# A change to a kernel

A Trainium2 kernel in raw Bass. Each change is traced through the code before it is run; then its result is given, and at the end why.

## The inputs

From the reference program:

~~~python
kernel_name = 'mk_flamingo_gated_d1_seqx_r8_a8e2fe'
~~~

The reference program's inputs, by name, type and shape:

~~~text
x: float32 [4, 256, 256]
ctx_2048: float32 [4, 256, 256]
g_xattn: float32 [1]
g_ffn: float32 [1]
L0_xattn_ln_w: float32 [256]
L0_xattn_ln_b: float32 [256]
L0_xattn_wq: float32 [2048, 256]
L0_xattn_wq_scale: float32 []
L0_xattn_q_in_scale: float32 [256]
L0_xattn_wqx: float32 [2048, 256]
L0_xattn_wqx_scale: float32 []
L0_xattn_qx_in_scale: float32 [256]
L0_xattn_wk: float32 [1024, 256]
L0_xattn_wk_scale: float32 []
L0_xattn_k_in_scale: float32 [256]
L0_xattn_wv: float32 [1024, 256]
L0_xattn_wv_scale: float32 []
L0_xattn_v_in_scale: float32 [256]
L0_xattn_w_kv_x: float32 [2048, 256]
L0_xattn_qln_w: float32 [128]
L0_xattn_qln_b: float32 [128]
L0_xattn_kln_w: float32 [128]
L0_xattn_kln_b: float32 [128]
L0_xattn_qxln_w: float32 [128]
L0_xattn_qxln_b: float32 [128]
L0_xattn_kxln_w: float32 [128]
L0_xattn_kxln_b: float32 [128]
L0_xattn_wproj: float32 [256, 4096]
L0_xattn_proj_w_scale: float32 []
L0_xattn_proj_in_scale: float32 []
L0_xattn_proj_smooth: float32 [4096]
L0_ffn_gate_w: float32 [64, 256]
L0_ffn_gate_up_proj: float32 [64, 256, 192]
L0_ffn_down_proj: float32 [64, 96, 256]
L0_ffn_shared_gate_w: float32 [192, 256]
L0_ffn_shared_up_w: float32 [192, 256]
L0_ffn_shared_down_w: float32 [256, 192]
~~~

## The kernel

This version passes the check below. Parts that the changes do not touch are left out, as marked.

~~~python
import concourse.bass as bass
from concourse import mybir
from contextlib import ExitStack
def flamingo_kernel(nc: bass.Bass, t: dict, out: bass.AP):
    F32 = mybir.dt.float32
    F32R = mybir.dt.float32r
    BF16 = mybir.dt.bfloat16
    U16 = mybir.dt.uint16
    ALU = mybir.AluOpType
    ACT = mybir.ActivationFunctionType
    AX = mybir.AxisListType
    P = 128
    NB, SEQ, H = t["x"].shape
    D = t["L0_xattn_qln_w"].shape[0]
    G = t["L0_xattn_wk"].shape[0] // D
    HPG = t["L0_xattn_wq"].shape[0] // D // G
    T = NB * SEQ
    NT = T // P
    TPB = SEQ // P
    HC = H // P
    NTYPE = 2
    EPS = 1e-5
    E, _, I2 = t["L0_ffn_gate_up_proj"].shape
    I = I2 // 2
    SI = t["L0_ffn_shared_gate_w"].shape[0]
    K = 6
    CAP = 64
    NPAIR = E // 2
    RING = 4
    XW = H + E + 2
    FP8_MAX = 448.0
    SM_SCALE = float(D) ** -0.5
    assert (NB, SEQ, H, D, G, HPG) == (4, 256, 256, 128, 8, 2)
    SCALARS = ["L0_xattn_wq_scale", "L0_xattn_wk_scale", "L0_xattn_wv_scale", "L0_xattn_wqx_scale",
# ... lines 35 to 37 left out
    with ctx:
        def sb(name, shape, dt=F32, of=attn_mem):
            return of.enter_context(nc.sbuf_tensor(name, shape, dt))
        def sem(name):
            return ctx.enter_context(nc.semaphore(name))
# ... lines 43 to 58 left out
        LNW, LNB, INS, QW, KW, SMO = 0, 2, 4, 12, 16, 20
# ... lines 60 to 93 left out
        proj_ps = attn_mem.enter_context(nc.psum_tensor("proj_ps", [P, 2, 512], F32))
        s_ps = attn_mem.enter_context(nc.psum_tensor("s_ps", [P, 2, TPB, SEQ], F32))
        pT_ps = attn_mem.enter_context(nc.psum_tensor("pT_ps", [P, 2, TPB, SEQ], F32))
        aux_ps = attn_mem.enter_context(nc.psum_tensor("aux_ps", [P, 2, 512], F32))
        attn_mem.close()
        def sm(name, shape, dt=F32):
            return sb(name, shape, dt, of=ctx)
# ... lines 101 to 137 left out
        rows_dram = nc.dram_tensor("rows_dram", [T + 1, XW], F32, kind="Internal").ap()
        out_ps = ctx.enter_context(nc.psum_tensor("out_ps", [P, NT, H], F32))
        work_ps = ctx.enter_context(nc.psum_tensor("work_ps", [P, 4, 512], F32))
# ... lines 141 to 161 left out
        aux_filled = sem("aux_filled")
# ... lines 163 to 167 left out
        smooth_ready = sem("smooth_ready")
# ... lines 169 to 231 left out
        PRO = (["vec"] + [f"h{i}" for i in range(4)] + [f"ctx{i}" for i in range(4)]
               + [f"w{i}" for i in range(4)] + ["Tq", "Tk", "Tqx"])
        NPRO = len(PRO)
        assert NPRO % 2 == 0
        def fills(first, last):
            names = []
            for b in range(NB + last):
                prev, cur, nxt = not (first and b == 0), b < NB, not (last and b >= NB - 1)
                names += [("PVx", b)] * prev
                names += [("Tq", b), ("Tk", b)] * nxt
                names += [("W0", b), ("W1", b)] * (b == 2 and not last)
                names += [("Tqx", b)] * nxt + [("OP", b)] * prev
                names += [("W2", b), ("W3", b)] * (b == 2 and not last)
                names += [("WP0", b), ("WP1", b)] * (b == 0)
                names += [("PVs", b)] * cur
            return names
        FIRST, MID, LAST = fills(True, False), fills(False, False), fills(False, True)
        assert len(FIRST) % 2 == 0 and len(MID) % 2 == 0
        class Fill:
            def __init__(self, start, half, i):
                self.bank, self.filled, self.free = i % 2, start + (i + 1), half + i // 2
                self.drained = self.free + 1
        def pro_fill(name):
            return Fill(0, 0, PRO.index(name))
        def fill(g, kind, name, b, back=0):
            skipped = len(MID) - len(FIRST)
            if kind == "first":
                if back:
                    return pro_fill(name)
                return Fill(NPRO, NPRO // 2, FIRST.index((name, b)))
            names = LAST if kind == "last" and not back else MID
            return Fill(g * len(MID) + (NPRO - skipped), g * (len(MID) // 2) + (NPRO - skipped) // 2,
                        names.index((name, b)) - back * len(MID))
        def fill_before(g, kind, name, b):
            return fill(g, kind, name, b - 1) if b > 0 else fill(g, kind, name, NB - 1, back=1)
        def wait(eng, s, value):
            if not (isinstance(value, int) and value <= 0):
                eng.wait_ge(s, value)
        def steps(g, kind):
            last = kind == "last"
            for b in range(NB + last):
                yield b, not (kind == "first" and b == 0), b < NB, not (last and b >= NB - 1)
        def pair_slots(it, kind):
            for u in range(RING + (kind == "last")):
                yield (it * RING + u, u % RING, not (kind == "first" and u == 0), u < RING,
                       not (kind == "last" and u >= RING - 1))
        NIT = NPAIR // RING
# ... lines 279 to 283 left out
        def _(sp):
            sp.dma_start(x_sb[:, :, :], t["x"].rearrange("b (n p) h -> p (b n) h", p=P)).then_inc(x_loaded, 16)
            sp.wait_ge(rows_clear, 1)
            for name, row in (("L0_xattn_ln_w", 0), ("L0_xattn_ln_b", 2), ("L0_xattn_q_in_scale", 4),
                              ("L0_xattn_k_in_scale", 6), ("L0_xattn_v_in_scale", 8),
# ... lines 289 to 292 left out
                n = t[name].shape[0] // P
                sp.dma_start(vec_rows[row:row + n, :], t[name].rearrange("(r p) -> r p", p=P)).then_inc(vec_loaded, 16)
            for i, name in enumerate(SCALARS):
                sp.dma_start(scal[:, i:i + 1], t[name].partition_broadcast(P)).then_inc(scal_loaded, 16)
            sp.dma_start(ctx_raw, t["ctx_2048"].rearrange("b (n p) h -> p (b n) h", p=P)).then_inc(ctx_loaded, 16)
            def load_w(g):
                for name, n, at, off in w_srcs:
                    sp.dma_start(w_raw[:, at:at + n, :],
                                 t[name][bass.ds(g * (n * D) + off, n * D), :].rearrange("(r p) h -> p r h", p=P)
                                 ).then_inc(w_loaded, 16)
            def load_wp(g):
                for ty in range(NTYPE):
                    sp.dma_start(wp_raw[:, :, ty, :],
                                 t["L0_xattn_wproj"][:, bass.ds(g * (HPG * D) + ty * G * HPG * D, HPG * D)]
                                 .rearrange("(o p) d -> p o d", p=P)).then_inc(wp_loaded, 16)
            def load_pair(i, u):
                sp.dma_start(w_up[:, u, :, :, :].rearrange("p e c j -> p (e c) j"),
                             t["L0_ffn_gate_up_proj"][bass.ds(i * 2, 2), :, :].rearrange("e (c p) j -> p (e c) j", p=P)
                             ).then_inc(wx_loaded[u], 16)
                sp.dma_start(w_down[:, u, :, :],
                             t["L0_ffn_down_proj"][bass.ds(i * 2, 2), :, :].rearrange("e i h -> i e h")
                             ).then_inc(wx_loaded[u], 16)
            load_w(0)
            load_wp(0)
            sp.dma_start(gate_raw[:, :], t["L0_ffn_gate_w"]).then_inc(raw_loaded, 16)
            for i, name in enumerate(("L0_ffn_shared_gate_w", "L0_ffn_shared_up_w")):
                sp.dma_start(shared_raw[:, 2 * i:2 * i + 2, :], t[name].rearrange("(a p) h -> p a h", a=2)
# ... lines 320 to 322 left out
            for u in range(RING):
                load_pair(u, u)
            sp.wait_ge(aux_filled, PRO.index("w3") + 1)
            load_w(1)
            sp.wait_ge(aux_filled, fill(0, "first", "WP1", 0).filled)
            load_wp(1)
            sp.wait_ge(aux_filled, fill(0, "first", "W3", 2).filled)
            load_w(2)
            with sp.Fori(1, G - 2) as g:
                sp.wait_ge(aux_filled, fill(g, "mid", "WP1", 0).filled)
                load_wp(g + 1)
                sp.wait_ge(aux_filled, fill(g, "mid", "W3", 2).filled)
                load_w(g + 2)
            sp.wait_ge(aux_filled, fill(G - 2, "mid", "WP1", 0).filled)
            load_wp(G - 1)
            sp.wait_ge(f_const_ready, 3)
            sp.dma_start(rows_dram[T:T + 1, :], zero_row[:, :]).then_inc(rows_stored, 16)
            sp.wait_ge(scores_ready, 1)
            sp.dma_start(rows_dram[0:T, :].rearrange("(n p) w -> p n w", p=P), xs[:, :, :]).then_inc(rows_stored, 16)
            with sp.Fori(1, NIT) as it:
                for u in range(RING):
                    sp.wait_ge(down_done, it * RING + (u - RING + 1))
                    load_pair(it * RING + u, u)
            out_v = out.rearrange("b (n p) h -> p (b n) h", p=P)
            for n in range(0, NT, 2):
                sp.wait_ge(x2_ready, n + 2)
                sp.dma_start(out_v[:, n:n + 2, :], x_sb[:, n:n + 2, :]).then_inc(out_stored, 16)
            sp.wait_ge(out_stored, 16 * (NT // 2))
        @block.gpsimd
        def _(pool):
# ... lines 353 to 364 left out
            def link(ins):
                chain[0] += 1
                ins.then_inc(pool_chain, 1)
            def rstd_of(n, i, tt):
                pool.wait_ge(ss_ready, n * 2 + (tt + 1))
                pool.sem_inc(pool_turn, 1)
                nc.gpsimd.tensor_scalar(var6[:, tt, :], ss[:, tt, :], 1.0 / D, EPS, ALU.mult, ALU.add
                                        ).then_inc(pool_chain, 1)
                pool.wait_ge(pool_chain, n * 2 + (tt + 1))
                if not (isinstance(n, int) and n == 0):
                    pool.wait_ge(qk_normed, n * 2 + (tt - 1))
                nc.gpsimd.tensor_tensor(rstd[:, tt, :], var6[:, tt, :], minus_half[:, 0:6], ALU.pow
                                        ).then_inc(rstd_ready, 1)
            def p_norm(m, r):
                pool.wait_ge(rsum_ready, m + 1)
                pool.sem_inc(pool_turn, 1)
                for st in range(TPB):
                    ins = nc.gpsimd.tensor_scalar(p_sb[:, r, st, :], p_sb[:, r, st, :], rsum[:, r, st:st + 1], 1.0,
                                                  ALU.mult, ALU.mult)
                ins.then_inc(p_ready, 1)
            def round_cat(n, par, ty):
                pool.wait_ge(magic_ready, n * 2 + (ty + 1))
                nc.gpsimd.tensor_tensor(z_bf[:, ty, :], yc_bf[:, ty, :], mg_bf[:, ty, :], ALU.add).then_inc(catq_ready, 1)
                pool.wait_ge(catq_ready, n * 4 + (2 * ty + 1))
                nc.gpsimd.tensor_tensor(catq[:, par, ty * HPG:(ty + 1) * HPG, :].rearrange("p a b -> p (a b)"),
                                        z_bf[:, ty, :], mg_bf[:, ty, :], ALU.subtract).then_inc(catq_ready, 1)
            for tt in range(TPB):
                rstd_of(0, 0, tt)
            def body(g, kind):
                for b, prev, cur, nxt in steps(g, kind):
                    n = g * NB + b
                    for k in range(4):
                        m = g * 16 + (4 * b + k)
                        if (prev or k > 0) and (cur or k == 0):
                            p_norm(m - 1, (k - 1) % 4)
                        if nxt and k < 2:
                            rstd_of(n + 1, 0, k)
                        if prev and k == 0:
                            round_cat(n - 1, (b - 1) % 2, 0)
                        if prev and k == 2:
                            round_cat(n - 1, (b - 1) % 2, 1)
            body(0, "first")
            with pool.Fori(1, G - 1) as g:
                body(g, "mid")
# ... lines 409 to 415 left out
            nc.gpsimd.iota(from_end[:, :], pattern=[[-1, T]], base=T, channel_multiplier=0,
                           allow_small_or_imprecise_dtypes=True).then_inc(f_const_ready, 1)
            nc.gpsimd.iota(iota_t[:, :], pattern=[[1, T]], base=0, channel_multiplier=0,
                           allow_small_or_imprecise_dtypes=True).then_inc(f_const_ready, 1)
            pool.wait_ge(f_const_clear, 1)
            nc.gpsimd.affine_select(out=pick[:, :, :], in_=pick[:, :, :], compare_op=ALU.not_equal, fill=1.0,
# ... lines 422 to 424 left out
            pool.wait_ge(rows_stored, 32)
            def gathers(it, first):
                if not first:
                    for u in range(RING):
# ... lines 429 to 446 left out
        def _(act):
            def evac(f, out_, func, **kw):
                return nc.scalar.activation(out_, aux_ps[:, f.bank, :], func, **kw)
            act.wait_ge(vec_ready, 1)
            for i in range(4):
                f = pro_fill(f"h{i}")
                c, half = i // 2, i % 2
                act.wait_ge(aux_filled, f.filled)
                evac(f, yT[:, c, half * 512:(half + 1) * 512], ACT.Identity,
                     scale=vec[:, LNW + c:LNW + c + 1], bias=vec[:, LNB + c:LNB + c + 1]).then_inc(aux_free[f.bank], 1)
# ... lines 457 to 461 left out
            def w_hi(i, f):
                c, x = i // 2, i % 2
                dst = wT[:, 0, c, x * 512:(x + 1) * 512]
                act.wait_ge(aux_filled, f.filled)
                src = aux_ps[:, f.bank, :]
                if x == 0:
                    nc.scalar.activation(dst[:, 0:256], src[:, 0:256], ACT.Copy, scale=wscale[:, 0, c:c + 1])
                    nc.scalar.activation(dst[:, 256:384], src[:, 256:384], ACT.Copy, scale=wscale[:, 1, c:c + 1])
                    nc.scalar.activation(dst[:, 384:512], src[:, 384:512], ACT.Copy, scale=wscale[:, 2, c:c + 1]
                                         ).then_inc(whi_ready, 1)
                else:
                    nc.scalar.activation(dst[:, 0:256], src[:, 0:256], ACT.Copy, scale=wscale[:, 3, c:c + 1])
                    nc.scalar.activation(dst[:, 256:512], src[:, 256:512], ACT.Copy).then_inc(whi_ready, 1)
# ... lines 475 to 477 left out
            def squares(n, b4, tt):
                act.wait_ge(proj_done, n * 2 + (tt + 1))
                wait(act, ss_ready, n * 2 + (tt - 1))
                pv = proj_ps[:, :, :]
                nc.scalar.activation(sq[:, tt, :].rearrange("p (a b) -> p a b", a=2), pv[:, :, 0:3 * D],
                                     ACT.Square).then_inc(sq_ready, 1)
                nc.scalar.activation(v_sb[:, b4, tt, :, :], pv[:, :, 3 * D:4 * D], ACT.Copy).then_inc(v_ready, 1)
            def evac_Tq(n, par, ty, f):
                act.wait_ge(aux_filled, f.filled)
                w = QW + 2 * ty
                nc.scalar.activation(qT[:, par, ty, :, :].rearrange("p a b -> p (a b)"), aux_ps[:, f.bank, :],
                                     ACT.Identity, scale=vec[:, w:w + 1], bias=vec[:, w + 1:w + 2]
                                     ).then_inc(aux_free[f.bank], 1)
            def evac_Tk(n, par, f):
                act.wait_ge(aux_filled, f.filled)
                for ty in range(NTYPE):
                    w = KW + 2 * ty
                    ins = nc.scalar.activation(kT[:, par, ty, :], aux_ps[:, f.bank, ty * SEQ:(ty + 1) * SEQ],
                                               ACT.Identity, scale=vec[:, w:w + 1], bias=vec[:, w + 1:w + 2])
                ins.then_inc(aux_free[f.bank], 1)
# ... lines 498 to 502 left out
            def exps(m, r):
                act.wait_ge(max_ready, m + 1)
                wait(act, pT_filled, m - 3)
                for st in range(TPB):
                    ins = nc.scalar.activation(p_sb[:, r, st, :], s_ps[:, r % 2, st, :], ACT.Exp,
                                               bias=negmax[:, r, st:st + 1],
                                               accum_out=psum_row[:, r, st:st + 1])
                ins.then_inc(exp_done, 1)
            def y_of(n, ty, f):
                act.wait_ge(aux_filled, f.filled)
                wait(act, magic_ready, n * 2 + (ty - 1))
                for h in range(HPG):
                    ins = nc.scalar.activation(y_bf[:, ty, h * SEQ:(h + 1) * SEQ],
                                               aux_ps[:, f.bank, h * SEQ:(h + 1) * SEQ], ACT.Copy,
                                               scale=smooth_g[:, 2 * ty + h:2 * ty + h + 1])
                ins.then_inc(aux_free[f.bank], 1)
            def shared_T(n):
                act.wait_ge(shared_T_filled, n + 1)
                nc.scalar.activation(s_actT[:, n % 2, :, :].rearrange("p a s -> p (a s)"),
                                     work_ps[0:SI // 2, 3, 0:2 * P], ACT.Copy).then_inc(shared_T_ready, 1)
            def body(g, kind):
                for b, prev, cur, nxt in steps(g, kind):
                    n = g * NB + b
                    if prev:
                        act.wait_ge(smooth_ready, g + (1 if b > 0 else 0))
                        y_of(n - 1, 0, fill_before(g, kind, "PVs", b))
                    if cur:
                        exps(g * 16 + 4 * b, 0)
                    if nxt:
                        squares(n + 1, (b + 1) % NB, 0)
                    if cur:
                        exps(g * 16 + (4 * b + 1), 1)
                    if nxt:
                        squares(n + 1, (b + 1) % NB, 1)
                    if prev:
                        y_of(n - 1, 1, fill(g, kind, "PVx", b))
                    if cur:
                        exps(g * 16 + (4 * b + 2), 2)
                    if nxt:
                        evac_Tq(n + 1, (b + 1) % 2, 0, fill(g, kind, "Tq", b))
                        evac_Tk(n + 1, (b + 1) % 2, fill(g, kind, "Tk", b))
                    if b == 2 and kind != "last":
                        w_hi(0, fill(g, kind, "W0", b))
                        w_hi(1, fill(g, kind, "W1", b))
                    if cur:
                        exps(g * 16 + (4 * b + 3), 3)
                    if nxt:
                        evac_Tq(n + 1, (b + 1) % 2, 1, fill(g, kind, "Tqx", b))
                    if b == 2 and kind != "last":
                        w_hi(2, fill(g, kind, "W2", b))
                        w_hi(3, fill(g, kind, "W3", b))
                    if b == 0:
                        for i in range(2):
                            f = fill(g, kind, f"WP{i}", b)
                            act.wait_ge(aux_filled, f.filled)
                            nc.scalar.activation(wpT[:, 0, 2 * i:2 * i + 2, :].rearrange("p a b -> p (a b)"),
                                                 aux_ps[:, f.bank, :], ACT.Copy).then_inc(wphi_ready, 1)
# ... lines 560 to 587 left out
            def eo_hi(i, u):
                act.wait_ge(down_done, i + 1)
                wait(act, combined, i)
                nc.scalar.activation(eo[:, 0, :], work_ps[:, 3, 0:H], ACT.Copy, scale=w_slot[:, u % 2:u % 2 + 1]
                                     ).then_inc(eo_hi_ready, 1)
            def evac_gxT(i, u):
                act.wait_ge(gxT_filled, i + 1)
                wait(act, up_done, i - 1)
                nc.scalar.activation(gxT[:, u % 2, :, :].rearrange("p c s -> p (c s)"), work_ps[:, 0, 0:HC * P],
                                     ACT.Copy).then_inc(gxT_ready, 1)
            def silus(i):
                act.wait_ge(up_done, i + 1)
                nc.scalar.activation(silu_g[:, :], work_ps[:, 1, 0:I], ACT.Silu).then_inc(silu_ready, 1)
# ... lines 601 to 614 left out
        def _(dve):
            chain = [0]
            def link(ins):
                chain[0] += 1
                ins.then_inc(dve_chain, 1)
                dve.wait_ge(dve_chain, chain[0])
# ... lines 621 to 672 left out
            def w_lo(i, f, count):
                c, x = i // 2, i % 2
                hi = wT[:, 0, c, x * 512:(x + 1) * 512].bitcast(F32)
                lo = wT[:, 1, c, x * 512:(x + 1) * 512]
                src = aux_ps[:, f.bank, :]
                dve.wait_ge(whi_ready, count)
                if x == 0:
                    for a, e, ty in ((0, 256, 0), (256, 384, 1), (384, 512, 2)):
                        ins = nc.vector.scalar_tensor_tensor(lo[:, a:e], src[:, a:e], wscale[:, ty, c:c + 1],
                                                             hi[:, a:e], ALU.mult, ALU.subtract)
                else:
                    nc.vector.scalar_tensor_tensor(lo[:, 0:256], src[:, 0:256], wscale[:, 3, c:c + 1],
                                                   hi[:, 0:256], ALU.mult, ALU.subtract)
                    ins = nc.vector.tensor_tensor(lo[:, 256:512], src[:, 256:512], hi[:, 256:512], ALU.subtract)
                ins.then_inc(aux_free[f.bank], 1)
            for i in range(4):
                w_lo(i, pro_fill(f"w{i}"), i + 1)
            def normed(n, tt):
                dve.wait_ge(sq_ready, n * 2 + (tt + 1))
                nc.vector.tensor_reduce(ss[:, tt, :], sq[:, tt, :].rearrange("p (a d) -> p a d", d=D), AX.X, ALU.add
                                        ).then_inc(ss_ready, 1)
            def scaled(n, tt, f):
                dve.wait_ge(rstd_ready, n * 2 + (tt + 1))
                dve.wait_ge(v_ready, n * 2 + (tt + 1))
                if f is not None:
                    dve.wait_ge(aux_filled, f.filled)
                nc.vector.tensor_tensor(
                    qk_tok[:, tt, :].rearrange("p (x a d) -> p x a d", x=2, d=D),
                    proj_ps[:, :, 0:3 * D].rearrange("p x (a d) -> p x a d", d=D),
                    rstd[:, tt, :].rearrange("p (x a) -> p x a", x=2).unsqueeze(3).to_broadcast([P, 2, 3, D]),
                    ALU.mult).then_inc(qk_normed, 1)
# ... lines 704 to 706 left out
            def maxes(m, r):
                dve.wait_ge(s_ready, m + 1)
                nc.vector.tensor_reduce(negmax[:, r, :], s_ps[:, r % 2, :, :], AX.X, ALU.max, negate=True
                                        ).then_inc(max_ready, 1)
            def recip(m, r):
                dve.wait_ge(exp_done, m + 1)
                nc.vector.reciprocal(rsum[:, r, :], psum_row[:, r, :]).then_inc(rsum_ready, 1)
            def evac_pT(m, r, f):
                dve.wait_ge(pT_filled, m + 1)
                if f is not None:
                    dve.wait_ge(aux_filled, f.filled)
                nc.vector.tensor_copy(pT_sb[:, r // 2, r % 2, :, :], pT_ps[:, r % 2, :, :]).then_inc(pT_ready, 1)
            def magic(n, ty, f):
                dve.wait_ge(aux_free[f.bank], f.drained)
                wait(dve, catq_ready, (n - 1) * 4 + 2 * (ty + 1))
                nc.vector.tensor_scalar(yc_bf[:, ty, :], y_bf[:, ty, :], FP8_MAX, -FP8_MAX, ALU.min, ALU.max
                                        ).then_inc(round_chain, 1)
                dve.wait_ge(round_chain, n * 4 + (2 * ty + 1))
                nc.vector.tensor_scalar(ex_bf[:, ty, :].bitcast(U16), yc_bf[:, ty, :].bitcast(U16), 0x7F80, None,
                                        ALU.bitwise_and).then_inc(round_chain, 1)
                dve.wait_ge(round_chain, n * 4 + (2 * ty + 2))
                nc.vector.tensor_scalar(mg_bf[:, ty, :], ex_bf[:, ty, :], 2.0 ** -6, 24.0, ALU.max, ALU.mult
                                        ).then_inc(magic_ready, 1)
            def add_acc(b, f):
                dve.wait_ge(aux_filled, f.filled)
                dst = acc[:, TPB * b:TPB * (b + 1), :].rearrange("p a b -> p (a b)")
                nc.vector.tensor_tensor(dst, aux_ps[:, f.bank, :], dst, ALU.add
                                        ).then_inc(aux_free[f.bank], 1)
            def body(g, kind):
                for b, prev, cur, nxt in steps(g, kind):
                    n = g * NB + b
                    for k in range(4):
                        m = g * 16 + (4 * b + k)
                        if cur:
                            maxes(m, k)
                        if (prev or k > 0) and (cur or k == 0):
                            recip(m - 1, (k - 1) % 4)
                        if nxt and k < 2:
                            normed(n + 1, k)
                        if (prev or k > 1) and (cur or k <= 1):
                            n_used = n - 1 if k < 2 else n
                            f = None
                            if not (isinstance(n_used, int) and n_used == 0):
                                f = fill_before(g, kind, "PVx" if k < 2 else "PVs", b)
                            evac_pT(m - 2, (k - 2) % 4, f)
                        if prev and k == 0:
                            magic(n - 1, 0, fill_before(g, kind, "PVs", b))
                        if nxt and k < 2:
                            f = fill_before(g, kind, "Tqx", b)
                            scaled(n + 1, k, f)
                        if prev and k == 2:
                            magic(n - 1, 1, fill(g, kind, "PVx", b))
                        if b == 0 and k == 2:
                            for ty in range(NTYPE):
                                ins = nc.vector.tensor_copy(smooth_g[:, 2 * ty:2 * ty + 2],
                                                            rvec[:, bass.ds(g * HPG + (SMO + ty * G * HPG), HPG)])
                            ins.then_inc(smooth_ready, 1)
                        if k == 3 and prev:
                            add_acc((b - 1) % NB, fill(g, kind, "OP", b))
                        if b == 2 and kind != "last" and k >= 2:
                            for i in (2 * k - 4, 2 * k - 3):
                                w_lo(i, fill(g, kind, f"W{i}", b), g * 4 + (4 + i + 1))
                        if b == 0 and k == 3:
                            for i in range(2):
                                f = fill(g, kind, f"WP{i}", b)
                                dve.wait_ge(wphi_ready, g * 2 + (i + 1))
                                blk = slice(2 * i, 2 * i + 2)
                                nc.vector.tensor_tensor(wpT[:, 1, blk, :].rearrange("p a b -> p (a b)"),
                                                        aux_ps[:, f.bank, :],
                                                        wpT[:, 0, blk, :].rearrange("p a b -> p (a b)").bitcast(F32),
                                                        ALU.subtract).then_inc(aux_free[f.bank], 1)
# ... lines 778 to 818 left out
            link(ins)
            nc.vector.tensor_scalar(mask[:, :, :], marked[:, :, 0:E], -2.0, None, ALU.is_equal).then_inc(mask_ready, 1)
            def shared_mult(n):
                dve.wait_ge(shared_silu_ready, n + 1)
                wait(dve, shared_T_filled, n - 1)
                nc.vector.tensor_tensor(s_act[:, n % 2, :], work_ps[:, 1 + n % 2, SI:2 * SI], sg_act[:, n % 2, :],
                                        ALU.mult).then_inc(shared_act_ready, 1)
# ... lines 826 to 853 left out
            def eo_lo(i, u):
                dve.wait_ge(eo_hi_ready, i + 1)
                nc.vector.scalar_tensor_tensor(eo[:, 1, :], work_ps[:, 3, 0:H], w_slot[:, u % 2:u % 2 + 1],
                                               eo[:, 0, :].bitcast(F32), ALU.mult, ALU.subtract).then_inc(eo_ready, 1)
            def build_onehot(i, u):
                wait(dve, combined, i - 1)
                nc.vector.tensor_scalar(onehot[:, u % 2, :], iota_t[:, :], tok_slot[:, bass.ds(i, 1)], None,
                                        ALU.is_equal).then_inc(onehot_ready, 1)
            def gated(i):
                dve.wait_ge(silu_ready, i + 1)
                wait(dve, hidT_filled, i)
                nc.vector.tensor_tensor(hid[:, :], work_ps[:, 1, I:2 * I], silu_g[:, :], ALU.mult
                                        ).then_inc(hid_ready, 1)
            def evac_hidT(i):
                dve.wait_ge(hidT_filled, i + 1)
                wait(dve, down_done, i)
                nc.vector.tensor_copy(hidT[:, :], work_ps[0:I, 2, 0:P]).then_inc(hidT_ready, 1)
# ... lines 871 to 889 left out
        def _(pe):
# ... lines 891 to 906 left out
            def fill_w(i, f):
                c, x = i // 2, i % 2
                wait(pe, aux_free[f.bank], f.free)
                for j in range(4):
                    blk = w_raw[:, 4 * x + j, c * P:(c + 1) * P]
                    dst = aux_ps[:, f.bank, j * P:(j + 1) * P]
                    if j < 3:
                        ins = nc.tensor.matmul(dst, blk, center[:, :], start=True, stop=True)
                    else:
                        ins = nc.tensor.transpose(dst, blk, ident[:, :])
                ins.then_inc(aux_filled, 1)
# ... lines 918 to 920 left out
            def project(n, b4, tt):
                wait(pe, qk_normed, n * 2 + tt)
                wait(pe, v_ready, n * 2 + tt)
                tok = slice(b4 * SEQ + tt * P, b4 * SEQ + (tt + 1) * P)
                for ty, bank, at, width in ((0, 0, 0, 256), (1, 0, 256, 128), (2, 0, 384, 128), (3, 1, 0, 256)):
                    dst = proj_ps[:, bank, at:at + width]
                    for c in range(HC):
                        for part in range(2):
                            nc.tensor.matmul(dst, xq[:, ty, c, tok], wT[:, part, c, bank * 512 + at:bank * 512 + at + width],
                                             start=(c == 0 and part == 0), stop=(c == HC - 1 and part == 1))
                terms = [(c, a, w) for c in range(HC) for a, w in ((0, 0), (0, 1), (1, 0))]
                for i, (c, a, w) in enumerate(terms):
                    ins = nc.tensor.matmul(proj_ps[:, 1, 256:512], ctxT[:, a, c, tok], wT[:, w, c, 768:1024],
                                           start=(i == 0), stop=(i == len(terms) - 1))
                ins.then_inc(proj_done, 1)
            def fill_T(which, f):
                pe_free(f)
                at = {"Tq": (0, 1), "Tk": (2, 5), "Tqx": (3, 4)}[which]
                for a, blk in enumerate(at):
                    for tt in range(TPB):
                        ins = nc.tensor.transpose(aux_ps[:, f.bank, a * SEQ + tt * P:a * SEQ + (tt + 1) * P],
                                                  qk_tok[:, tt, blk * D:(blk + 1) * D], ident[:, :])
                ins.then_inc(aux_filled, 1)
            def pe_free(f):
                wait(pe, aux_free[f.bank], f.free)
# ... lines 946 to 952 left out
            for which in ("Tq", "Tk", "Tqx"):
                fill_T(which, pro_fill(which))
            def scores(g, kind, b, k):
                m = g * 16 + (4 * b + k)
                ty, h, par = k // 2, k % 2, b % 2
                wait(pe, exp_done, m - 1)
                for st in range(TPB):
                    ins = nc.tensor.matmul(s_ps[:, k % 2, st, :], qT[:, par, ty, h, st * P:(st + 1) * P],
                                           kT[:, par, ty, :], start=True, stop=True)
                ins.then_inc(s_ready, 1)
            def fill_pT(m, r):
                pe.wait_ge(p_ready, m + 1)
                wait(pe, pT_ready, m - 1)
                for tt in range(TPB):
                    for st in range(TPB):
                        ins = nc.tensor.transpose(pT_ps[:, r % 2, tt, st * P:(st + 1) * P],
                                                  p_sb[:, r, st, tt * P:(tt + 1) * P], ident[:, :])
                ins.then_inc(pT_filled, 1)
            def fill_pv(n, b4, ty, f):
                pe_free(f)
                pe.wait_ge(pT_ready, n * 4 + 2 * (ty + 1))
                for tt in range(TPB):
                    ins = nc.tensor.matmul(aux_ps[:, f.bank, :], v_sb[:, b4, tt, ty, :], pT_sb[:, ty, :, tt, :],
                                           start=(tt == 0), stop=(tt == TPB - 1))
                ins.then_inc(aux_filled, 1)
            def fill_op(n, par, f):
                pe_free(f)
                pe.wait_ge(catq_ready, n * 4 + 4)
                for tt in range(TPB):
                    for blk in range(NTYPE * HPG):
                        for part in range(2):
                            ins = nc.tensor.matmul(aux_ps[:, f.bank, tt * H:(tt + 1) * H],
                                                   catq[:, par, blk, tt * P:(tt + 1) * P], wpT[:, part, blk, :],
                                                   start=(blk == 0 and part == 0),
                                                   stop=(blk == NTYPE * HPG - 1 and part == 1))
                ins.then_inc(aux_filled, 1)
            def fill_wp(i, f):
                pe_free(f)
                for h in range(HPG):
                    for o in range(2):
                        ins = nc.tensor.transpose(aux_ps[:, f.bank, h * H + o * P:h * H + (o + 1) * P],
                                                  wp_raw[:, o, i, h * D:(h + 1) * D], ident[:, :])
                ins.then_inc(aux_filled, 1)
            def body(g, kind):
                for b, prev, cur, nxt in steps(g, kind):
                    n = g * NB + b
                    m = g * 16 + 4 * b
                    if cur:
                        wait_T(g, kind, b)
                        scores(g, kind, b, 0)
                    if nxt:
                        if b == NB - 1:
                            wait_W(g, kind)
                        project(n + 1, (b + 1) % NB, 0)
                    if prev:
                        fill_pT(m - 1, 3)
                    if cur:
                        scores(g, kind, b, 1)
                    if nxt:
                        project(n + 1, (b + 1) % NB, 1)
                    if prev:
                        fill_pv(n - 1, (b - 1) % NB, 1, fill(g, kind, "PVx", b))
                    if cur:
                        fill_pT(m, 0)
                    if cur:
                        scores(g, kind, b, 2)
                    if nxt:
                        pe.wait_ge(qk_normed, n * 2 + 4)
                        fill_T("Tq", fill(g, kind, "Tq", b))
                        fill_T("Tk", fill(g, kind, "Tk", b))
                    if b == 2 and kind != "last":
                        pe.wait_ge(w_loaded, g * 96 + 192)
                        fill_w(0, fill(g, kind, "W0", b))
                        fill_w(1, fill(g, kind, "W1", b))
                    if cur:
                        fill_pT(m + 1, 1)
                    if cur:
                        scores(g, kind, b, 3)
                    if nxt:
                        fill_T("Tqx", fill(g, kind, "Tqx", b))
                    if prev:
                        if b == 1:
                            wait_WP(g, kind)
                        fill_op(n - 1, (b - 1) % 2, fill(g, kind, "OP", b))
                    if b == 2 and kind != "last":
                        fill_w(2, fill(g, kind, "W2", b))
                        fill_w(3, fill(g, kind, "W3", b))
                    if b == 0:
                        pe.wait_ge(wp_loaded, g * 32 + 32)
                        for i in range(2):
                            fill_wp(i, fill(g, kind, f"WP{i}", b))
                    if cur:
                        fill_pv(n, b, 0, fill(g, kind, "PVs", b))
                    if cur:
                        fill_pT(m + 2, 2)
            def wait_T(g, kind, b):
                for name in ("Tq", "Tk", "Tqx"):
                    f = fill_before(g, kind, name, b)
                    pe.wait_ge(aux_free[f.bank], f.drained)
            def wait_W(g, kind):
                for name in ("W2", "W3"):
                    f = fill(g, kind, name, 2)
                    pe.wait_ge(aux_free[f.bank], f.drained)
            def wait_WP(g, kind):
                for name in ("WP0", "WP1"):
                    f = fill(g, kind, name, 0)
                    pe.wait_ge(aux_free[f.bank], f.drained)
            body(0, "first")
            with pe.Fori(1, G - 1) as g:
# ... lines 1062 to 1091 left out
            def shared_up(n):
                wait(pe, shared_act_ready, n - 1)
                for c in range(HC):
                    ins = nc.tensor.matmul(work_ps[:, 1 + n % 2, 0:2 * SI], hxT[:, c, n * P:(n + 1) * P],
                                           sguT[:, c, :], start=(c == 0), stop=(c == HC - 1))
                ins.then_inc(shared_up_done, 1)
            def shared_transpose(n):
                pe.wait_ge(shared_act_ready, n + 1)
                wait(pe, shared_T_ready, n)
                for a in range(2):
                    ins = nc.tensor.transpose(work_ps[0:SI // 2, 3, a * P:(a + 1) * P],
                                              s_act[:, n % 2, a * (SI // 2):(a + 1) * (SI // 2)], ident[:, :])
                ins.then_inc(shared_T_filled, 1)
            def shared_down(n):
                pe.wait_ge(shared_T_ready, n + 1)
                for a in range(2):
                    nc.tensor.matmul(out_ps[:, n, :], s_actT[:, n % 2, a, :], sdT[:, a, :],
                                     start=(a == 0 and n % 2 == 0), stop=False, skip_group_check=True)
# ... lines 1110 to 1128 left out
            def transpose_gx(it, i, u):
                pe.wait_ge(gx_loaded[u], it * 16 + 16)
                wait(pe, gxT_ready, i)
                for c in range(HC):
                    ins = nc.tensor.transpose(work_ps[:, 0, c * P:(c + 1) * P], gx[:, u, c * P:(c + 1) * P], ident[:, :])
                ins.then_inc(gxT_filled, 1)
# ... lines 1135 to 1151 left out
            def transpose_hid(i):
                pe.wait_ge(hid_ready, i + 1)
                wait(pe, hidT_ready, i)
                nc.tensor.transpose(work_ps[0:I, 2, 0:P], hid[:, :], ident[:, :]).then_inc(hidT_filled, 1)
# ... lines 1156 to 1184 left out
_OUT = (4, 256, 256)
def kernel(**inputs):
# ... lines 1187 to 1192 left out
    for name in sorted(inputs):
# ... lines 1194 to 1197 left out
        args[name] = nc.dram_tensor(f"in_{name}", a.shape, _mybir.dt.from_np(a.dtype), kind="ExternalInput").ap()
    out = nc.dram_tensor("out_0", _OUT, _mybir.dt.float32, kind="ExternalOutput").ap()
# ... lines 1200 to 1203 left out
~~~

## The check

Each version is built for the chip and then run in the instruction-level simulator with its race detector on. The run must end, and the outputs must be finite and agree with the reference within bounds. A version can fail by a data race, a semaphore race, a deadlock, NaN or inf, wrong values, a read of memory that it has not written, or a refusal by the build. The simulator fills memory that was never written with NaN and refuses most reads of bytes that still belong to an earlier tile.

## Change 1, to the kernel above

~~~diff
--- before.py
+++ after.py
@@ -233,19 +233,22 @@
                + [f"w{i}" for i in range(4)] + ["Tq", "Tk", "Tqx"])
         NPRO = len(PRO)
         assert NPRO % 2 == 0
-        def fills(first, last):
+        def steps(kind):
+            first, last = kind == "first", kind == "last"
+            for b in range(NB + 2 * last):
+                yield (b, not (first and b == 0) and not b == NB + 1, not (first and b <= 1), b < NB,
+                       not (last and b >= NB - 1))
+        def fills(kind):
             names = []
-            for b in range(NB + last):
-                prev, cur, nxt = not (first and b == 0), b < NB, not (last and b >= NB - 1)
-                names += [("PVx", b)] * prev
-                names += [("Tq", b), ("Tk", b)] * nxt
-                names += [("W0", b), ("W1", b)] * (b == 2 and not last)
-                names += [("Tqx", b)] * nxt + [("OP", b)] * prev
-                names += [("W2", b), ("W3", b)] * (b == 2 and not last)
-                names += [("WP0", b), ("WP1", b)] * (b == 0)
-                names += [("PVs", b)] * cur
+            for b, p1, p2, cur, nxt in steps(kind):
+                names += [("PVs", b)] * p1
+                names += [("OP", b)] * p2 + [("Tq", b)] * nxt
+                names += [("W0", b), ("W1", b)] * (b == 2 and kind != "last")
+                names += [("Tk", b), ("Tqx", b)] * nxt + [("PVx", b)] * p1
+                names += [("W2", b), ("W3", b)] * (b == 2 and kind != "last")
+                names += [("WP0", b), ("WP1", b)] * (b == 1)
             return names
-        FIRST, MID, LAST = fills(True, False), fills(False, False), fills(False, True)
+        FIRST, MID, LAST = fills("first"), fills("mid"), fills("last")
         assert len(FIRST) % 2 == 0 and len(MID) % 2 == 0
         class Fill:
             def __init__(self, start, half, i):
@@ -267,10 +270,6 @@
         def wait(eng, s, value):
             if not (isinstance(value, int) and value <= 0):
                 eng.wait_ge(s, value)
-        def steps(g, kind):
-            last = kind == "last"
-            for b in range(NB + last):
-                yield b, not (kind == "first" and b == 0), b < NB, not (last and b >= NB - 1)
         def pair_slots(it, kind):
             for u in range(RING + (kind == "last")):
                 yield (it * RING + u, u % RING, not (kind == "first" and u == 0), u < RING,
@@ -324,16 +323,16 @@
                 load_pair(u, u)
             sp.wait_ge(aux_filled, PRO.index("w3") + 1)
             load_w(1)
-            sp.wait_ge(aux_filled, fill(0, "first", "WP1", 0).filled)
+            sp.wait_ge(aux_filled, fill(0, "first", "WP1", 1).filled)
             load_wp(1)
             sp.wait_ge(aux_filled, fill(0, "first", "W3", 2).filled)
             load_w(2)
             with sp.Fori(1, G - 2) as g:
-                sp.wait_ge(aux_filled, fill(g, "mid", "WP1", 0).filled)
+                sp.wait_ge(aux_filled, fill(g, "mid", "WP1", 1).filled)
                 load_wp(g + 1)
                 sp.wait_ge(aux_filled, fill(g, "mid", "W3", 2).filled)
                 load_w(g + 2)
-            sp.wait_ge(aux_filled, fill(G - 2, "mid", "WP1", 0).filled)
+            sp.wait_ge(aux_filled, fill(G - 2, "mid", "WP1", 1).filled)
             load_wp(G - 1)
             sp.wait_ge(f_const_ready, 3)
             sp.dma_start(rows_dram[T:T + 1, :], zero_row[:, :]).then_inc(rows_stored, 16)
@@ -391,18 +390,18 @@
             for tt in range(TPB):
                 rstd_of(0, 0, tt)
             def body(g, kind):
-                for b, prev, cur, nxt in steps(g, kind):
+                for b, p1, p2, cur, nxt in steps(kind):
                     n = g * NB + b
                     for k in range(4):
                         m = g * 16 + (4 * b + k)
-                        if (prev or k > 0) and (cur or k == 0):
+                        if cur if k > 0 else p1:
                             p_norm(m - 1, (k - 1) % 4)
                         if nxt and k < 2:
                             rstd_of(n + 1, 0, k)
-                        if prev and k == 0:
+                        if p2 and k == 0:
+                            round_cat(n - 2, b % 2, 1)
+                        if p1 and k == 2:
                             round_cat(n - 1, (b - 1) % 2, 0)
-                        if prev and k == 2:
-                            round_cat(n - 1, (b - 1) % 2, 1)
             body(0, "first")
             with pool.Fori(1, G - 1) as g:
                 body(g, "mid")
@@ -521,29 +520,31 @@
                 nc.scalar.activation(s_actT[:, n % 2, :, :].rearrange("p a s -> p (a s)"),
                                      work_ps[0:SI // 2, 3, 0:2 * P], ACT.Copy).then_inc(shared_T_ready, 1)
             def body(g, kind):
-                for b, prev, cur, nxt in steps(g, kind):
+                for b, p1, p2, cur, nxt in steps(kind):
                     n = g * NB + b
-                    if prev:
-                        act.wait_ge(smooth_ready, g + (1 if b > 0 else 0))
-                        y_of(n - 1, 0, fill_before(g, kind, "PVs", b))
+                    if p2:
+                        act.wait_ge(smooth_ready, g + (1 if b > 1 else 0))
+                        y_of(n - 2, 1, fill_before(g, kind, "PVx", b))
                     if cur:
                         exps(g * 16 + 4 * b, 0)
                     if nxt:
                         squares(n + 1, (b + 1) % NB, 0)
+                    if p1:
+                        act.wait_ge(smooth_ready, g + (1 if b > 0 else 0))
+                        y_of(n - 1, 0, fill(g, kind, "PVs", b))
                     if cur:
                         exps(g * 16 + (4 * b + 1), 1)
                     if nxt:
                         squares(n + 1, (b + 1) % NB, 1)
-                    if prev:
-                        y_of(n - 1, 1, fill(g, kind, "PVx", b))
                     if cur:
                         exps(g * 16 + (4 * b + 2), 2)
                     if nxt:
                         evac_Tq(n + 1, (b + 1) % 2, 0, fill(g, kind, "Tq", b))
-                        evac_Tk(n + 1, (b + 1) % 2, fill(g, kind, "Tk", b))
                     if b == 2 and kind != "last":
                         w_hi(0, fill(g, kind, "W0", b))
                         w_hi(1, fill(g, kind, "W1", b))
+                    if nxt:
+                        evac_Tk(n + 1, (b + 1) % 2, fill(g, kind, "Tk", b))
                     if cur:
                         exps(g * 16 + (4 * b + 3), 3)
                     if nxt:
@@ -551,7 +552,7 @@
                     if b == 2 and kind != "last":
                         w_hi(2, fill(g, kind, "W2", b))
                         w_hi(3, fill(g, kind, "W3", b))
-                    if b == 0:
+                    if b == 1:
                         for i in range(2):
                             f = fill(g, kind, f"WP{i}", b)
                             act.wait_ge(aux_filled, f.filled)
@@ -733,40 +734,37 @@
                 nc.vector.tensor_tensor(dst, aux_ps[:, f.bank, :], dst, ALU.add
                                         ).then_inc(aux_free[f.bank], 1)
             def body(g, kind):
-                for b, prev, cur, nxt in steps(g, kind):
+                for b, p1, p2, cur, nxt in steps(kind):
                     n = g * NB + b
                     for k in range(4):
                         m = g * 16 + (4 * b + k)
                         if cur:
                             maxes(m, k)
-                        if (prev or k > 0) and (cur or k == 0):
+                        if cur if k > 0 else p1:
                             recip(m - 1, (k - 1) % 4)
                         if nxt and k < 2:
                             normed(n + 1, k)
-                        if (prev or k > 1) and (cur or k <= 1):
-                            n_used = n - 1 if k < 2 else n
-                            f = None
-                            if not (isinstance(n_used, int) and n_used == 0):
-                                f = fill_before(g, kind, "PVx" if k < 2 else "PVs", b)
-                            evac_pT(m - 2, (k - 2) % 4, f)
-                        if prev and k == 0:
-                            magic(n - 1, 0, fill_before(g, kind, "PVs", b))
+                        if p2 and k == 0:
+                            magic(n - 2, 1, fill_before(g, kind, "PVx", b))
+                        if k < 2 and p1:
+                            evac_pT(m - 2, k + 2, fill_before(g, kind, "PVx", b) if p2 else None)
+                        if k >= 2 and cur:
+                            evac_pT(m - 2, k - 2, fill(g, kind, "PVs", b) if p1 else None)
                         if nxt and k < 2:
-                            f = fill_before(g, kind, "Tqx", b)
-                            scaled(n + 1, k, f)
-                        if prev and k == 2:
-                            magic(n - 1, 1, fill(g, kind, "PVx", b))
-                        if b == 0 and k == 2:
+                            scaled(n + 1, k, fill_before(g, kind, "Tqx", b))
+                        if b == 1 and k == 1:
                             for ty in range(NTYPE):
                                 ins = nc.vector.tensor_copy(smooth_g[:, 2 * ty:2 * ty + 2],
                                                             rvec[:, bass.ds(g * HPG + (SMO + ty * G * HPG), HPG)])
                             ins.then_inc(smooth_ready, 1)
-                        if k == 3 and prev:
-                            add_acc((b - 1) % NB, fill(g, kind, "OP", b))
+                        if p2 and k == 2:
+                            add_acc((b - 2) % NB, fill(g, kind, "OP", b))
                         if b == 2 and kind != "last" and k >= 2:
                             for i in (2 * k - 4, 2 * k - 3):
                                 w_lo(i, fill(g, kind, f"W{i}", b), g * 4 + (4 + i + 1))
-                        if b == 0 and k == 3:
+                        if p1 and k == 2:
+                            magic(n - 1, 0, fill(g, kind, "PVs", b))
+                        if b == 1 and k == 3:
                             for i in range(2):
                                 f = fill(g, kind, f"WP{i}", b)
                                 dve.wait_ge(wphi_ready, g * 2 + (i + 1))
@@ -994,59 +992,59 @@
                                                   wp_raw[:, o, i, h * D:(h + 1) * D], ident[:, :])
                 ins.then_inc(aux_filled, 1)
             def body(g, kind):
-                for b, prev, cur, nxt in steps(g, kind):
+                for b, p1, p2, cur, nxt in steps(kind):
                     n = g * NB + b
                     m = g * 16 + 4 * b
                     if cur:
-                        wait_T(g, kind, b)
+                        wait_T(g, kind, b, ("Tq", "Tk"))
                         scores(g, kind, b, 0)
+                    if p1:
+                        fill_pT(m - 2, 2)
                     if nxt:
                         if b == NB - 1:
                             wait_W(g, kind)
                         project(n + 1, (b + 1) % NB, 0)
-                    if prev:
+                    if cur:
+                        scores(g, kind, b, 1)
+                    if p1:
+                        fill_pv(n - 1, (b - 1) % NB, 0, fill(g, kind, "PVs", b))
                         fill_pT(m - 1, 3)
-                    if cur:
-                        scores(g, kind, b, 1)
                     if nxt:
                         project(n + 1, (b + 1) % NB, 1)
-                    if prev:
-                        fill_pv(n - 1, (b - 1) % NB, 1, fill(g, kind, "PVx", b))
-                    if cur:
+                    if cur:
+                        wait_T(g, kind, b, ("Tqx",))
+                        scores(g, kind, b, 2)
                         fill_pT(m, 0)
-                    if cur:
-                        scores(g, kind, b, 2)
+                    if p2:
+                        if b == 2:
+                            wait_WP(g, kind)
+                        fill_op(n - 2, b % 2, fill(g, kind, "OP", b))
                     if nxt:
                         pe.wait_ge(qk_normed, n * 2 + 4)
                         fill_T("Tq", fill(g, kind, "Tq", b))
-                        fill_T("Tk", fill(g, kind, "Tk", b))
                     if b == 2 and kind != "last":
                         pe.wait_ge(w_loaded, g * 96 + 192)
                         fill_w(0, fill(g, kind, "W0", b))
                         fill_w(1, fill(g, kind, "W1", b))
-                    if cur:
-                        fill_pT(m + 1, 1)
+                    if nxt:
+                        fill_T("Tk", fill(g, kind, "Tk", b))
                     if cur:
                         scores(g, kind, b, 3)
                     if nxt:
                         fill_T("Tqx", fill(g, kind, "Tqx", b))
-                    if prev:
-                        if b == 1:
-                            wait_WP(g, kind)
-                        fill_op(n - 1, (b - 1) % 2, fill(g, kind, "OP", b))
+                    if cur:
+                        fill_pT(m + 1, 1)
+                    if p1:
+                        fill_pv(n - 1, (b - 1) % NB, 1, fill(g, kind, "PVx", b))
                     if b == 2 and kind != "last":
                         fill_w(2, fill(g, kind, "W2", b))
                         fill_w(3, fill(g, kind, "W3", b))
-                    if b == 0:
+                    if b == 1:
                         pe.wait_ge(wp_loaded, g * 32 + 32)
                         for i in range(2):
                             fill_wp(i, fill(g, kind, f"WP{i}", b))
-                    if cur:
-                        fill_pv(n, b, 0, fill(g, kind, "PVs", b))
-                    if cur:
-                        fill_pT(m + 2, 2)
-            def wait_T(g, kind, b):
-                for name in ("Tq", "Tk", "Tqx"):
+            def wait_T(g, kind, b, names):
+                for name in names:
                     f = fill_before(g, kind, name, b)
                     pe.wait_ge(aux_free[f.bank], f.drained)
             def wait_W(g, kind):
@@ -1055,7 +1053,7 @@
                     pe.wait_ge(aux_free[f.bank], f.drained)
             def wait_WP(g, kind):
                 for name in ("WP0", "WP1"):
-                    f = fill(g, kind, name, 0)
+                    f = fill(g, kind, name, 1)
                     pe.wait_ge(aux_free[f.bank], f.drained)
             body(0, "first")
             with pe.Fori(1, G - 1) as g:
~~~

### Trace

1. The hunks in order.
 - Fill table: `steps` takes only `kind` and yields p1, p2; `last` has NB+2 trips. `fills` now goes PVs, OP, Tq, W0/W1, Tk, Tqx, PVx, W2/W3, with WP0/WP1 at b == 1. This sets bank, `filled` and `free` for every use of `aux_ps` in the group bodies.
 - Old `steps` removed.
 - sp: the waits before `load_wp` use index ("WP1", 1).
 - Pool: `round_cat` splits into (n-2, 1) at k = 0 and (n-1, 0) at k = 2; touches `catq`, `catq_ready`.
 - ACT: `y_of(n-2, 1)` opens a trip, `y_of(n-1, 0)` follows the first `squares`, `evac_Tk` follows W1, WP moves to b == 1; touches `y_bf`, `aux_free`.
 - DVE: `magic`, `evac_pT`, `add_acc`, the smooth copy and the WP subtraction move; touches `pT_sb`, `acc`, `smooth_g`, `wpT`.
 - PE: new order of scores, transposes, PV, OP and weight fills; `wait_T` takes names; `wait_WP` uses b = 1.

2. Counts of the table. FIRST: b0 gives Tq0 Tk1 Tqx2. b1 gives PVs3 Tq4 Tk5 Tqx6 PVx7 WP0 8 WP1 9. b2 gives PVs10 OP11 Tq12 W0 13 W1 14 Tk15 Tqx16 PVx17 W2 18 W3 19. b3 gives six more, so 26. MID is 6+8+10+6 = 30. Both are even, so the asserts hold. `skipped` = 4, NPRO = 16, so g = 1 starts at 30+12 = 42 = 16+26, and half at 15+6 = 21 = 8+13. Going back from g = 1, PVx of b3 is 29-30 = -1: bank 1, free 20; in FIRST it is 25: bank 1, free 8+12 = 20. The numbering agrees.

3. Does `fill_before` ever ask for an absent name? In `first`, PVx is asked for only under p2, so b >= 2, and ("PVx", 1) exists. In `last`, b = 5 asks for ("PVx", 4); p1 holds at b = 4, so it exists. In `first`, Tq, Tk and Tqx at b = 0 go to `pro_fill`. No lookup fails.

4. Does `pT_sb` get overwritten early? `evac_pT(m - 2, k + 2, ...)` waits for the PVx of trip b-1 when p2, which is the preceding reader of the ty = 1 half. `evac_pT(m - 2, k - 2, ...)` waits for PVs of this trip, the preceding reader of the ty = 0 half. At first-kind b = 1, k < 2 the value None is right, since no PV fill has read the ty = 1 half. Closed by those `f` arguments.

5. Does `catq` with two parities survive OP being two trips late? `round_cat(n-1, ..., 0)` in trip n overwrites what `fill_op(n-3)` read in trip n-1. It waits on `magic_ready`, `magic` waits for PVs of trip n to be drained, and `y_of` waits for its `filled` count, which PE posts after that OP. The Trainium skill states that matmuls start and complete in program order, so the chain orders the overwrite. Round order is (0,0), (0,1), (1,0), matching the `catq_ready` waits of `n * 4 + (2 * ty + 1)`.

6. Now the bank waits, trip by trip. First kind, b = 0: Tq0, Tk1, Tqx2 are drained by ACT's `evac_Tq`, `evac_Tk`, `evac_Tqx` positions in the same trip. PE waits for the frees of the prologue fills that share the banks. Nothing there points ahead.

7. First kind, b = 1 on PE: PVs3 waits for Tk1 free, drained in ACT's trip 0. Tq4 waits for Tqx2, also drained in trip 0. Tk5 waits for PVs3, drained by `y_of(n - 1, 0, fill(g, kind, "PVs", b))` before exps 1. Tqx6 waits for Tq4, drained after exps 2. PVx7 waits for Tk5, drained by `evac_Tk` after that. All these drains lie earlier in ACT's trip 1 than the WP loop.

8. Next PE issues `fill_wp(0, WP0)`, index 8, bank 0, free 8+4 = 12: it needs indices 0, 2, 4, 6 drained. Tqx6 is drained by ACT after exps 3, so WP0 proceeds and `aux_filled` reaches 16+9 = 25.

9. Then `fill_wp(1, WP1)`, index 9, bank 1, free 8 + 9//2 = 12. `pe_free(f)` waits for `aux_free[1]` >= 12. The prologue gives 8; FIRST indices 1, 3, 5 give 11. The twelfth must come from draining PVx7. Who drains PVx7?

10. The only instruction that frees a PV fill is in `y_of`: `ins.then_inc(aux_free[f.bank], 1)`. `magic` only waits on that count. PVx of trip 1 is passed to `y_of(n - 2, 1, fill_before(g, kind, "PVx", b))` under `if p2:`, at the top of ACT's trip b = 2. In trip 1 p2 is false (`not (first and b <= 1)`), and nothing else in trip 1 reads PVx7.

11. Can ACT reach trip 2? At the end of trip 1 stands `if b == 1:` with `act.wait_ge(aux_filled, f.filled)` for i = 0 and 1. For i = 1 the value is 16+10 = 26. `aux_filled` is raised only by PE fills, and PE sits in `pe_free` of WP1 with the count at 25. ACT's program therefore stays at that wait, and its `y_of` for PVx7 comes after it.

12. Could another engine break the circle? DVE in b = 1, k = 3 waits for `wphi_ready`: the first WP block gets through and frees bank 0, the second waits for ACT's second WP copy. Its increment for WP0 goes to bank 0, not bank 1. Pool and sp raise no `aux_free`. A later increment on bank 1 would need a later fill. The circle is PE waiting for ACT's `y_of`, and ACT waiting for PE's WP1.

13. Did the old order have it? There `y_of(n - 1, 1, fill(g, kind, "PVx", b))` stood before exps 2 of the same trip, ahead of all W and WP copies, so PVx was always drained first. The move of PVx to the end of the trip, with the drain in the next trip, removed that.

14. The same pattern repeats at b = 2: W3 (index 19 in FIRST) needs PVx17 drained, while `w_hi(3, ...)` stands before the next trip's `y_of`. It is never reached. In step 6 the mention of `evac_Tqx` means the second `evac_Tq` call; the conclusion is unaffected.

15. Remaining places: `smooth_g` is rewritten at b = 1, k = 1 after `magic(n-2, 1)` has waited on the final old-group `y_of`, and `y_of` at b = 1 waits for the new count. `add_acc((b - 2) % NB)` matches `fill_op(n - 2)`. Lines left out (prologue parts, the closing body calls, the later phases) cannot supply a bank-1 free between these two points.

16. Weighing: numbering, buffer reuse and round order hold where followed. The circle at first-kind b = 1, between PE's `pe_free` for WP1 and ACT's wait for WP1 ahead of the PVx drain, does not depend on timing and comes in the first group, before any output is written. The forecast is a deadlock.

Verdict before the run: it deadlocks (chance of passing: 3 in 100).

### Result

The version deadlocked.

~~~text
DeadlockException: Deadlock detected!
simulate(): machine quiescent with 7 timeline(s) still parked — deadlock:
  Core 0: DVE waits for ACT, ACT waits for DVE.
  The program has branches, so an instruction said to be still to come may never run.
  Core 0: DVE is stuck at I-2060 (TensorReduce, kernel.py:693): sq_ready (Sem130) is 5 and must be >= 6. ACT I-1014 (Activation, kernel.py:481) would add 1, but comes 7 instructions after I-1005, where ACT is stuck; 18 more instructions would add to it.
  Core 0: ACT is stuck at I-1005 (EventSemaphore, just before kernel.py:514): smooth_ready (Sem128) is 0 and must be >= 1. DVE I-2068 (TensorCopy, kernel.py:757) would add 1, but comes 5 instructions after I-2060, where DVE is stuck; 2 more instructions would add to it.
  Core 0: SP is stuck at I-106 (DMACopy, kernel.py:304): aux_filled (Sem121) is 20 and must be >= 26. PE I-3621 (Matmult, kernel.py:939) would add 1, but comes 4 instructions after I-3617, where PE is stuck; 78 more instructions would add to it.
  Core 0: PL is stuck at I-323 (EventSemaphore, just before kernel.py:370): ss_ready (Sem132) is 5 and must be >= 6. DVE I-2060 (TensorReduce, kernel.py:693) would add 1, but DVE is stuck at it; 18 more instructions would add to it.
  Core 0: PE is stuck at I-3617 (EventSemaphore, just before kernel.py:939): qk_normed (Sem134) is 5 and must be >= 6. DVE I-2066 (TensorTensor, kernel.py:700) would add 1, but comes 3 instructions after I-2060, where DVE is stuck; 18 more instructions would add to it.
~~~

## Trying a fix

ACT is held at `smooth_ready` 0 of 1, before `y_of(n - 1, 0, ...)` of first-kind b = 1. DVE would raise it in the smooth copy at k = 1, but stands before it in `normed(2, 1)`, which needs `sq_ready` 6 and has 5. The sixth is ACT's second `squares`, after that `y_of`. The copy's new place, `b == 1 and k == 1`, set this off. At k = 0 it is before that `normed` and still after `magic(n - 2, 1)`, the old group's last reader. Hidden behind it is the circle of steps 9 to 11, and of step 14 for W3: a second weight fill needs PVx drained, which ACT does only in the next trip. Filling W2, W3, WP0 and WP1 before PVx, in table and on PE, keeps the late drain.

~~~diff
--- before.py
+++ after.py
@@ -245,7 +245,8 @@
                 names += [("OP", b)] * p2 + [("Tq", b)] * nxt
                 names += [("W0", b), ("W1", b)] * (b == 2 and kind != "last")
-                names += [("Tk", b), ("Tqx", b)] * nxt + [("PVx", b)] * p1
+                names += [("Tk", b), ("Tqx", b)] * nxt
                 names += [("W2", b), ("W3", b)] * (b == 2 and kind != "last")
                 names += [("WP0", b), ("WP1", b)] * (b == 1)
+                names += [("PVx", b)] * p1
             return names
         FIRST, MID, LAST = fills("first"), fills("mid"), fills("last")
@@ -753,5 +754,5 @@
                         if nxt and k < 2:
                             scaled(n + 1, k, fill_before(g, kind, "Tqx", b))
-                        if b == 1 and k == 1:
+                        if b == 1 and k == 0:
                             for ty in range(NTYPE):
                                 ins = nc.vector.tensor_copy(smooth_g[:, 2 * ty:2 * ty + 2],
@@ -1035,6 +1036,4 @@
                     if cur:
                         fill_pT(m + 1, 1)
-                    if p1:
-                        fill_pv(n - 1, (b - 1) % NB, 1, fill(g, kind, "PVx", b))
                     if b == 2 and kind != "last":
                         fill_w(2, fill(g, kind, "W2", b))
@@ -1044,4 +1043,6 @@
                         for i in range(2):
                             fill_wp(i, fill(g, kind, f"WP{i}", b))
+                    if p1:
+                        fill_pv(n - 1, (b - 1) % NB, 1, fill(g, kind, "PVx", b))
             def wait_T(g, kind, b, names):
                 for name in names:
~~~

The smooth copy no longer waits for anything behind ACT's wait. WP0, WP1, W2 and W3 now need only Tk and Tqx drained, PVx needs WP0 or W2 drained at DVE's k = 3, and the next OP needs PVx, drained at the top of ACT's trip. FIRST and MID stay 26 and 30, with equal tails. The remaining risk is the left-out code after the last group, which may rest on its old ending. A pass is likely. Chance of passing: 82 in 100.

The patched version passed the check.

The pass shows that the two moves together remove the reported stall; neither was run alone, and the patched version was not run on a chip. The cure adds no wait instruction, but in trips 1 and 2 PVx is now issued behind two weight fills, and its bank wait there is for WP0 or W2 to be drained. "`magic(n - 2, 1)`, the old group's last reader" is false: `y_of(n - 2, 1, ...)` reads `smooth_g`, and `magic` waits for its drain. The forecast's risk in left-out code did not show.

## Why change 1 failed

The rule comes from code and message: an engine's program cannot pass a wait whose increment lies behind another wait that depends on it. Before the change the copy stood at `b == 0 and k == 2`, one trip ahead of the wait for its count. By the code the same rule covers the second circle: a fill needs the fill two places earlier drained. The Trainium skill's hang page names unsatisfiable semaphore waits as a usual cause, so a chip would hang too (not run).

The trace in hindsight. The outcome came by another cause: steps 9 to 11 decided it with the WP1/PVx7 circle, which this run never reached. Step 8, "`aux_filled` reaches 16+9 = 25", and step 11, "with the count at 25", are false for this run, which stops at 20 = 16+4, after PVs3. So are step 11's placing of ACT at the WP1 wait and step 12's "the first WP block gets through and frees bank 0": both engines park before any WP fill. Step 16 ranks the WP1 circle as the fault met, and it comes second. Step 15 looked at the copy at k = 1 and the `y_of` wait, but did not test DVE's `normed` before it.

By the code the WP1 circle, and step 14's W3 one, are real as second faults (not run by themselves). The patched version has neither, since it places PVx after W3 and WP1 in both the table and PE's order.

To carry over. When a reordering moves a semaphore's increment or its wait, list every wait ahead of the increment on its engine, and check that none needs, directly or through other engines, work that the waiting engine issues only after its own wait. After finding one circle, test earlier waits in the same trip before ranking it first.
